# A change to a kernel

A Trainium2 kernel in raw Bass. Each change is traced through the code before it is run; then its result is given, and at the end why.

## The inputs

From the reference program:

~~~python
kernel_name = 'mk_conv_seq_d4_conv_nchw1024_r4_b827c9'
~~~

The reference program's inputs, by name, type and shape:

~~~text
x: float32 [1, 256, 32, 32]
L0_conv_mask: float32 [1, 4, 8, 8]
L0_conv_w1: float32 [64, 64, 1, 1]
L0_conv_w2: float32 [64, 16, 3, 3]
L0_conv_w3: float32 [256, 16, 1, 1]
L1_conv_w1: float32 [64, 256, 1, 1]
L1_conv_gn1_scale: float32 [64]
L1_conv_gn1_bias: float32 [64]
L1_conv_w_off: float32 [27, 64, 3, 3]
L1_conv_b_off: float32 [27]
L1_conv_w2: float32 [64, 64, 3, 3]
L1_conv_gn2_scale: float32 [64]
L1_conv_gn2_bias: float32 [64]
L1_conv_w3: float32 [256, 64, 1, 1]
L1_conv_gn3_scale: float32 [256]
L1_conv_gn3_bias: float32 [256]
L2_conv_w1: float32 [64, 256, 1, 1]
L2_conv_b1: float32 [64]
L2_conv_w_off: float32 [18, 64, 3, 3]
L2_conv_b_off: float32 [18]
L2_conv_w2: float32 [64, 64, 3, 3]
L2_conv_b2: float32 [64]
L2_conv_w3: float32 [256, 64, 1, 1]
L2_conv_b3: float32 [256]
L3_conv_theta_w: float32 [16, 256]
L3_conv_theta_b: float32 [16]
L3_conv_phi_w: float32 [16, 256]
L3_conv_phi_b: float32 [16]
L3_conv_g_w: float32 [16, 256]
L3_conv_g_b: float32 [16]
L3_conv_w_w: float32 [256, 16]
L3_conv_w_b: float32 [256]
L3_conv_bn_gamma: float32 [256]
L3_conv_bn_beta: float32 [256]
~~~

## The kernel

This version passes the check below. Parts that the changes do not touch are left out, as marked.

~~~python
from contextlib import ExitStack
import concourse.bass as bass
from concourse import mybir
F32 = mybir.dt.float32
F32R = mybir.dt.float32r
I32 = mybir.dt.int32
ALU = mybir.AluOpType
ACT = mybir.ActivationFunctionType
P = 128
C = 256
CT = C // P
H = W = 32
N = H * W
HALF = N // 2
TILES = N // P
ROWS = P // W
HID = 64
TAPS = 9
DENSE = 2
GTAPS = TAPS - DENSE
PAIRS = GTAPS // 2
CHUNKS = DENSE * TILES
PARTS = [(0, 4), (4, GTAPS)]
UNITS = len(PARTS) * TILES
IDLE = [13, 6, 14, 8, 12, 8, 10, 2, 6, 2, 4, 2, 3, 3, 1, 1]
LAG = 2
BESIDE = [0, 0, 1, 1, 2, 1, 1, 2, 1, 1, 2, 1, 1, 2, 0, 0]
RESIDUAL = [1, 0, 1, 2]
AHEAD = 2
FIRST_TAP_ENDS = [sum(BESIDE[:u + 1]) >= TILES for u in range(UNITS)].index(True)
PREPARE = [(-1, -1, -1), (3, FIRST_TAP_ENDS - AHEAD, 5)]
HRING = 3
SRING = 4
CORNERS = 4
PATCH = CORNERS * HID
PW = W + 2
GROUPS0 = 4
G0 = HID // GROUPS0
D = 16
EPS = 1e-5
MAGIC = 1.5 * 2.0 ** 23
SLOT = 32
RUN = N // P
RING = 5
TPAD = H
FIRST = [("w1c", CT * G0), ("w1m", CT * GROUPS0), ("mask", 64), ("w2c", TAPS * G0),
         ("w2m", GROUPS0), ("w3c", HID), ("w3m", GROUPS0), ("ident", P)]
SECOND = [("g2", P), ("g8", P), ("base", 3 * TILES * TAPS), ("dbase", 3 * CHUNKS), ("sel", 3 * DENSE), ("ramp", W + P),
          ("b1w1", CT * HID), ("b1off", TAPS * 27), ("b1boff", 27), ("b1w2", (PAIRS + 1) * HID), ("b1wd", DENSE * HID), ("b1w3", C),
          ("gn1s", 1), ("gn1b", 1), ("gn2s", 1), ("gn2b", 1), ("gn3s", CT), ("gn3b", CT),
          ("b2w1", CT * HID), ("b2off", TAPS * 18), ("b2boff", 18), ("b2w2", (PAIRS + 1) * HID), ("b2wd", DENSE * HID), ("b2w3", C),
          ("b2b1", 1), ("b2b2", 1), ("b2b3", CT),
          ("tpgw", CT * 4 * D), ("pgb", 2 * D), ("thb", 1), ("www", C),
          ("bns", CT), ("bnb", CT)]
B_C1 = 0
B_OM = 2
B_ST = [2, 3]
B_SMALL = 3
B_OFF = 4
B_V = 0
B_D = [4, 5]
B_Y = 6
B_C3 = 4
def width(fields):
    return sum(n for _, n in fields)
def conv_chain(nc, x_in, first_in, second_in, wb_in, out):
    with ExitStack() as ctx:
        def sb(name, shape, dt=F32):
            return ctx.enter_context(nc.sbuf_tensor(name, shape, dt))
        def sem(name):
            return ctx.enter_context(nc.semaphore(name))
# ... lines 72 to 79 left out
        for tile, fields in ((first, FIRST), (second, SECOND)):
            at = 0
            for name, n in fields:
                fld[name] = tile[:, at:at + n]
                at += n
        ident = fld["ident"]
        mask_x = sb("mask_x", [HID, 8, W])
        mask = sb("mask", [P, N])
        w1bd = sb("w1bd", [P, CT, GROUPS0, G0])
        w2s = sb("w2s", [P, TAPS, 2, HID], F32R)
        w3bd = sb("w3bd", [HID, GROUPS0, HID])
        feat = sb("feat", [HID, N + RUN])
        split = sb("split", [P, PW, PW], F32R)
        offw = [sb(f"offw{b}", [P, TAPS, 4, SLOT], F32R) for b in range(2)]
        om_sb = sb("om_sb", [2 * SLOT, N])
        om_split = sb("om_split", [P, N], F32R)
        m0 = sb("m0", [P, N])
        hid = 3 * [sb("hid", [HID, N])]
        feat_t = sb("feat_t", [P, RUN + 1, HID])
        bias_pos = [sb(f"bias_pos{b}", [P, 3, TILES, TAPS]) for b in range(2)]
        pos = sb("pos", [P, 3, TILES * TAPS])
        low = sb("low", [P, 2, TILES * TAPS])
        row_y = sb("row_y", [P, TILES * TAPS])
        dist = sb("dist", [P, 2, TILES * TAPS])
        absd = sb("absd", [P, 2, 2, TILES * TAPS])
        hat = sb("hat", [P, 2, 2, TILES * TAPS])
        sig = sb("sig", [P, TILES * TAPS])
        corner_w = sb("corner_w", [P, TILES * TAPS * CORNERS])
        hat_m = sb("hat_m", [P, 2, TILES * TAPS])
        idx = [sb(f"idx{b}", [P, TILES * TAPS], I32) for b in range(2)]
        G = sb("G", [P, RING, GTAPS, PATCH])
        GW = sb("GW", [P, CORNERS, GTAPS, HID])
        GA = sb("GA", [P, 2, GTAPS, HID])
        GS = sb("GS", [P, 2, GTAPS, HID])
# ... lines 114 to 116 left out
        V = sb("V", [P, TILES, DENSE, HID])
# ... lines 118 to 126 left out
        S = [S_own[:], x0[:, 0, :], x0[:, 1, :], mask[:]]
        sT = sb("sT", [P, 2, PAIRS + 1, P])
        st = sb("st", [P, CT, 2, 6])
        mv = sb("mv", [P, CT, 2])
        gm = sb("gm", [P, CT, 2])
        var = sb("var", [P, CT])
        rstd = sb("rstd", [P, CT])
        sc = sb("sc", [P, CT])
        nb = sb("nb", [P, CT])
        zeros = sb("zeros", [P, P])
        warm = sb("warm", [TPAD, 1])
        half_neg = sb("half_neg", [P, CT])
        pgT = feat[0:2 * D]
        pg = sb("pg", [P, TILES, 2 * D])
        th = sb("th", [2 * D, N])
        mt = sb("mt", [D, D])
        at_w = sb("at_w", [D + 1, C])
        ps = ctx.enter_context(nc.psum_tensor("ps", [P, 8, 512], F32))
        table = [nc.dram_tensor(f"table{b}", (TPAD + N, PATCH), F32, kind="Internal").ap()
                 for b in range(2)]
        s_first, s_second, s_wb = sem("s_first"), sem("s_second"), sem("s_wb")
        s_x = [sem(f"s_x{t}") for t in range(CT)]
        s_zero = sem("s_zero")
        s_const = sem("s_const")
        s_wbd = sem("s_wbd")
        s_masked = sem("s_masked")
        s_low = sem("s_low")
        s_d = sem("s_d")
# ... lines 155 to 172 left out
        s_sb = sem("s_sb")
        s_tr = sem("s_tr")
        s_om = sem("s_om")
        s_ftA, s_ftD = sem("s_ftA"), sem("s_ftD")
        s_tab = [sem(f"s_tab{b}") for b in range(2)]
        s_pos, s_idx, s_dist, s_abs = sem("s_pos"), sem("s_idx"), sem("s_dist"), sem("s_abs")
        s_hat, s_sig, s_w4 = sem("s_hat"), sem("s_sig"), sem("s_w4")
        s_gather = [[[sem(f"s_gather{b}_{t}_{part}") for part in range(len(PARTS))]
                     for t in range(TILES)] for b in range(2)]
        s_gw = sem("s_gw")
# ... lines 183 to 207 left out
        block = ctx.enter_context(nc.Block())
        def half(ap, h):
            return ap[:, h * HALF:(h + 1) * HALF]
        def half_rows(h):
            return slice(1 + h * H // 2, 1 + (h + 1) * H // 2)
        def as_rows(ap):
            return ap.rearrange("p (y x) -> p y x", x=W)
        def quarter(m, h):
            return ps[:, B_C3 + 2 * m + h, :]
        def chunks_at(u):
            return range(sum(BESIDE[:u]), sum(BESIDE[:u + 1]))
        def prepared_at(u, b):
            return [(i, axis) for i in range(DENSE) for axis in range(3 - b)
                    if PREPARE[i][axis] == u]
        QUARTERS = [(h, m) for h in range(2) for m in range(CT)]
        LAST_QUARTERS = [(0, 1), (0, 0), (1, 0), (1, 1)]
        order = [(b, i, axis, h) for b in range(2) for i in range(DENSE)
                 for axis in range(0, 3 - b, 2) for h in range(2)]
        def turn(*which):
            return order.index(which) % len(B_D), order.index(which) // len(B_D)
        def table_view(tab, row, side):
            return tab[row:row + N, side * P:(side + 1) * P].rearrange("(p j) e -> p j e", j=RUN)
        def table_source():
            ap = feat_t[:, 0:RUN, :]
            return bass.AP(ap.tensor, ap.offset, [list(ap.ap[0]), [HID, RUN], [1, 2 * HID]])
        @block.sync
        def _(sp):
            sp.dma_start(first[:], first_in).then_inc(s_first, 16)
            sp.dma_start(x0[:, 1, :], x_in[1]).then_inc(s_x[1], 16)
            sp.dma_start(second[:], second_in).then_inc(s_second, 16)
            sp.dma_start(at_w[D:D + 1, :], wb_in).then_inc(s_wb, 16)
            sp.wait_ge(s_zero, 1)
            for b in range(2):
                sp.dma_start(table[b][0:TPAD, 0:P], zeros[0:TPAD]).then_inc(s_tab[b], 16)
                sp.dma_start(table[b][N:N + TPAD, P:PATCH], zeros[0:TPAD]).then_inc(s_tab[b], 16)
            for b in range(2):
                sp.wait_ge(s_ftA, b + 1)
                sp.wait_ge(s_ftD, b + 1)
                sp.dma_start(table_view(table[b], TPAD, 0), table_source()).then_inc(s_tab[b], 16)
            for h, m in QUARTERS:
                sp.wait_ge(s_yo[m], h + 1)
                sp.dma_start(half(out[m], h), half(yo[:, m, :], h)).then_inc(s_out, 16)
            sp.wait_ge(s_out, 16 * len(QUARTERS))
        @block.gpsimd
        def _(pool):
            pool.memset(zeros[:], 0.0).then_inc(s_zero, 1)
            pool.memset(split[:].bitcast(F32), 0.0).then_inc(s_const, 1)
            for b in range(2):
                pool.memset(offw[b][:].bitcast(F32), 0.0).then_inc(s_const, 1)
            pool.memset(feat[:, N:], 0.0).then_inc(s_const, 1)
            pool.memset(half_neg[:], -0.5).then_inc(s_const, 1)
            pool.memset(th[:], 1.0).then_inc(s_const, 1)
            def power(norm, p, m):
                pool.wait_ge(s_var, norm)
                pool.tensor_tensor(rstd[0:p, 0:m], var[0:p, 0:m], half_neg[0:p, 0:m],
                                   ALU.pow).then_inc(s_pow, 1)
            def gathers(b):
                pool.wait_ge(s_tab[b], 64)
                for t in range(TILES):
                    done = b * TILES + t
                    if t % (TILES // 2) == 0:
                        pool.wait_ge(s_idx, 2 * b + t // (TILES // 2) + 1)
                    if done >= RING:
                        pool.wait_ge(s_gw, len(PARTS) * (done - RING + 1))
                    for k in range(GTAPS):
                        n = t * TAPS + k
                        pool.indirect_dma_start(
                            out=G[:, done % RING, k, :], out_offset=None, in_=table[b],
                            in_offset=bass.IndirectOffsetOnAxis(ap=idx[b][:, n:n + 1], axis=0),
                        ).then_inc(s_gather[b][t][int(k >= PARTS[1][0])], 16)
            power(1, HID, 1)
            gathers(0)
            power(2, HID, 1)
            power(3, P, CT)
            gathers(1)
            power(4, P, CT)
        @block.vector
        def _(dve):
            steps = [0]
            bias_steps = [0]
            def then(ins):
                steps[0] += 1
                ins.then_inc(s_d, 1)
                dve.wait_ge(s_d, steps[0])
            def channel_stats(norm, p, m):
                for i in range(m):
                    then(dve.bn_aggr(mv[0:p, i, :], st[0:p, i, :, :].rearrange("p a b -> p (a b)")))
                for i in range(m):
                    ins = dve.scalar_tensor_tensor(out=mv[0:p, i, 1:2], in0=mv[0:p, i, 0:1],
                                                   scalar=mv[0:p, i, 0:1], in1=mv[0:p, i, 1:2],
                                                   op0=ALU.mult, op1=ALU.add)
                    ins.then_inc(s_mv, 1) if i == m - 1 else then(ins)
            def scale_bias(norm, p, m, mean, gamma, beta):
                then(dve.tensor_scalar(nb[0:p, 0:m], mean, -1.0, None, ALU.mult))
                dve.wait_ge(s_pow, norm)
                then(dve.tensor_tensor(sc[0:p, 0:m], rstd[0:p, 0:m], gamma, ALU.mult))
                for i in range(m):
                    dve.scalar_tensor_tensor(out=nb[0:p, i:i + 1], in0=nb[0:p, i:i + 1],
                                             scalar=sc[0:p, i:i + 1], in1=beta[:, i:i + 1],
                                             op0=ALU.mult, op1=ALU.add).then_inc(s_sb, 1)
                bias_steps[0] += m
                dve.wait_ge(s_sb, bias_steps[0])
            def group_norm(norm, p, m, gamma, beta):
                dve.wait_ge(s_gm, norm)
                then(dve.tensor_copy(gm[0:p, 0:m, :],
                                     ps[0:p, B_OM, 0:2 * m].rearrange("p (m s) -> p m s", s=2)))
                for i in range(m):
                    then(dve.scalar_tensor_tensor(out=var[0:p, i:i + 1], in0=gm[0:p, i, 0:1],
                                                  scalar=gm[0:p, i, 0:1], in1=gm[0:p, i, 1:2],
                                                  op0=ALU.mult, op1=ALU.subtract))
                dve.tensor_scalar(var[0:p, 0:m], var[0:p, 0:m], -1.0, EPS, ALU.mult,
                                  ALU.add).then_inc(s_var, 1)
                scale_bias(norm, p, m, gm[0:p, 0:m, 0], gamma, beta)
# ... lines 321 to 336 left out
            dve.tensor_tensor(w2s[:, :, 1], w2, w2s[:, :, 0].bitcast(F32),
                              ALU.subtract).then_inc(s_wbd, 1)
            dve.tensor_tensor(w3bd[:], fld["w3c"][0:HID, None, :].to_broadcast([HID, GROUPS0, HID]),
                              fld["w3m"][0:HID, :, None].to_broadcast([HID, GROUPS0, HID]),
# ... lines 341 to 350 left out
            for h in range(2):
                dve.wait_ge(s_hi[0], h + 1)
                dve.tensor_tensor(split[HID:P, half_rows(h), 1:1 + W], as_rows(half(m0[0:HID], h)),
                                  split[0:HID, half_rows(h), 1:1 + W].bitcast(F32),
                                  ALU.subtract).then_inc(s_lo[0], 1)
            dve.wait_ge(s_second, 16)
            base = fld["base"].rearrange("p (a t k) -> p a t k", a=3, k=TAPS)
            dve.tensor_copy(sel[:].rearrange("p d a q -> p (d a) q"),
                            fld["sel"][:, :, None].to_broadcast([P, 3 * DENSE, P])).then_inc(s_sel, 1)
            dve.tensor_copy(ramp[:], fld["ramp"][0:1, :]).then_inc(s_sel, 1)
            dbase = fld["dbase"].rearrange("p (a d t) -> p a d t", a=3, d=DENSE)
            def offset_operands(b):
                bo = fld[f"b{b + 1}boff"].rearrange("p (a k) -> p a k", k=TAPS)
                dve.tensor_tensor(dbias[b][:, 0:3 - b], dbase[:, 0:3 - b],
                                  bo[:, 0:3 - b, GTAPS:, None].to_broadcast([P, 3 - b, DENSE, TILES]),
                                  ALU.add).then_inc(s_dbias, 1)
                n = (3 - b) * TAPS
                for a in range(3 - b):
                    dve.tensor_tensor(bias_pos[b][:, a], base[:, a],
                                      bo[:, a, None, :].to_broadcast([P, TILES, TAPS]),
                                      ALU.add).then_inc(s_bpos, 1)
                w = fld[f"b{b + 1}off"].rearrange("p (t o) -> p t o", o=n)
                then(dve.tensor_copy(offw[b][:, :, 0, 0:n], w))
                dve.tensor_tensor(offw[b][:, :, 1, 0:n], w, offw[b][:, :, 0, 0:n].bitcast(F32),
                                  ALU.subtract).then_inc(s_offw, 1)
            offset_operands(0)
            for h in range(2):
                dve.wait_ge(s_low, h + 1)
                then(dve.tensor_tensor(half(m0[0:HID], h), ps[0:HID, B_OM + h, :],
                                       half(m0[0:HID], h), ALU.add))
                dve.scalar_tensor_tensor(out=half(hid[0], h), in0=half(m0[0:HID], h), scalar=0.0,
                                         in1=half(mask[0:HID], h), op0=ALU.max,
                                         op1=ALU.mult).then_inc(s_hid[0], 1)
            for q, (h, m) in enumerate(QUARTERS):
                if m:
                    dve.wait_ge(s_c3[0], q + 1)
                    dve.tensor_scalar(half(x1[:, m, :], h), quarter(m, h), 0.0, None,
                                      ALU.max).then_inc(s_xd[0], 1)
            offset_operands(1)
            def split_image(b):
                for h in range(2):
                    rows = slice(1 + h * H // 2, 1 + (h + 1) * H // 2)
                    src = as_rows(half(feat, h))
                    dve.wait_ge(s_pad[b], h + 1)
                    hi = split[0:HID, rows, 1:1 + W]
                    dve.tensor_copy(hi, src).then_inc(s_hi[b], 1)
                    dve.wait_ge(s_hi[b], h + 1)
                    dve.tensor_tensor(split[HID:P, rows, 1:1 + W], src, hi.bitcast(F32),
                                      ALU.subtract).then_inc(s_lo[b], 1)
            def sampling(b):
                axes = 3 - b
                dve.wait_ge(s_tr, b + 1)
                dve.tensor_copy(feat_t[:, RUN, :], ps[:, B_C1 + 1, 0:HID]).then_inc(s_ftD, 1)
                if b:
                    dve.wait_ge(s_w4, 1)
                if not b:
                    dve.wait_ge(s_bpos, 5)
                for h in range(2):
                    om = (ps[:, B_OM + h, 0:TILES * SLOT]
                          .rearrange("p (t s o) -> p t s o", s=2, o=SLOT))
                    tiles = slice(h * TILES // 2, (h + 1) * TILES // 2)
                    n = slice(h * TILES // 2 * TAPS, (h + 1) * TILES // 2 * TAPS)
                    dve.wait_ge(s_om, 2 * b + h + 1)
                    out_pos = pos[:, 0:axes, n].rearrange("p a (t k) -> p t a k", k=TAPS)
                    for part, other in enumerate((bias_pos[b][:, 0:axes, tiles]
                                                  .rearrange("p a t k -> p t a k"), out_pos)):
                        dve.tensor_tensor(
                            out_pos,
                            om[:, :, part, 0:axes * TAPS].rearrange("p t (a k) -> p t a k", k=TAPS),
                            other, ALU.add).then_inc(s_pos, 1)
                        dve.wait_ge(s_pos, 4 * b + 2 * h + part + 1)
                    then(dve.tensor_scalar(low[:, :, n], pos[:, 0:2, n], -0.5, 0.0, ALU.add, ALU.max))
                    then(dve.tensor_scalar(low[:, :, n], low[:, :, n], MAGIC, MAGIC + W - 2,
                                           ALU.add, ALU.min))
                    then(dve.tensor_scalar(row_y[:, n], low[:, 1, n], MAGIC - TPAD // W, float(W),
                                           ALU.subtract, ALU.mult))
                    dve.scalar_tensor_tensor(out=idx[b][:, n], in0=low[:, 0, n], scalar=MAGIC,
                                             in1=row_y[:, n], op0=ALU.subtract,
                                             op1=ALU.add).then_inc(s_idx, 1)
                for h in range(2):
                    dve.wait_ge(s_omhi, 2 * b + h + 1)
                    dve.tensor_tensor(half(om_split[2 * SLOT:], h), half(om_sb, h),
                                      half(om_split[0:2 * SLOT], h).bitcast(F32),
                                      ALU.subtract).then_inc(s_omlo, 1)
                dve.scalar_tensor_tensor(out=dist[:], in0=low[:], scalar=MAGIC, in1=pos[:, 0:2],
                                         op0=ALU.subtract, op1=ALU.subtract).then_inc(s_dist, 1)
                dve.wait_ge(s_hat, b + 1)
                hy = hat[:, :, 1, :]
                if b == 0:
                    dve.wait_ge(s_sig, 1)
                    then(dve.tensor_tensor(hat_m[:], hat[:, :, 1, :],
                                           sig[:, None, :].to_broadcast([P, 2, TILES * TAPS]), ALU.mult))
                    hy = hat_m[:]
                w4 = corner_w[:].rearrange("p (n y x) -> p n y x", x=2, y=2)
                hx = hat[:, :, 0, :]
                dve.tensor_tensor(
                    w4, hx.rearrange("p r n -> p n r")[:, :, None, :].to_broadcast([P, TILES * TAPS, 2, 2]),
                    hy.rearrange("p r n -> p n r")[:, :, :, None].to_broadcast([P, TILES * TAPS, 2, 2]),
                    ALU.mult).then_inc(s_w4, 1)
                dve.wait_ge(s_w4, b + 1)
            def modulate(i):
                dve.wait_ge(s_hx, i + 1)
                for h in range(2):
                    n, count = turn(0, i, 2, h)
                    dve.wait_ge(s_free[n], count + 1)
                dve.tensor_tensor(hat_x[:, i], hat_x[:, i], mod_x[:], ALU.mult).then_inc(s_hxm, 1)
                dve.wait_ge(s_hxm, i + 1)
            def hidden_stats(h):
                dve.wait_ge(s_c2[1], h + 1)
                then(dve.bn_stats(st[0:HID, 0, h, :], ps[0:HID, B_C1 + h, :]))
            def weigh(b):
                for h in range(2):
# ... lines 463 to 465 left out
                def product(c):
                    cd = b * CHUNKS + c
                    if c % TILES == 0:
                        if b == 0:
                            modulate(c // TILES)
                        else:
                            dve.wait_ge(s_hx, DENSE + c // TILES + 1)
                    dve.wait_ge(s_hy, cd + 1)
                    if cd >= SRING:
                        dve.wait_ge(s_dense, cd - SRING + 1)
                    dve.tensor_tensor(S[cd % SRING], hat_y[cd % HRING], hat_x[:, c // TILES],
                                      ALU.mult).then_inc(s_S, 1)
                for u in range(UNITS):
                    if u == UNITS - 1 and not b:
                        hidden_stats(0)
                    chunks = list(chunks_at(u + 1))
                    t, part = divmod(u, len(PARTS))
                    k0, k1 = PARTS[part]
                    done = b * UNITS + u
                    w = corner_w[:, (t * TAPS + k0) * CORNERS:(t * TAPS + k1) * CORNERS]
                    dve.wait_ge(s_gather[b][t][part], 16 * (k1 - k0))
                    if done >= 2:
                        dve.wait_ge(s_gs, done - 1)
                    dve.tensor_tensor(
                        GW[:, :, k0:k1].rearrange("p c k e -> p k c e"),
                        G[:, (b * TILES + t) % RING, k0:k1].rearrange("p k (c e) -> p k c e", e=HID),
                        w.rearrange("p (k c) -> p k c", c=CORNERS)[:, :, :, None]
                        .to_broadcast([P, k1 - k0, CORNERS, HID]), ALU.mult).then_inc(s_gw, 1)
                    if chunks:
                        product(chunks.pop(0))
# ... lines 496 to 533 left out
            for h in range(2):
                dve.wait_ge(s_pgm, h + 1)
                tiles = slice(h * TILES // 2, (h + 1) * TILES // 2)
                dve.tensor_tensor(pg[:, tiles], ps[:, B_OM + h, 0:TILES * D]
                                  .rearrange("p (t e) -> p t e", e=2 * D),
                                  fld["pgb"][:, None, :].to_broadcast([P, TILES // 2, 2 * D]),
                                  ALU.add).then_inc(s_pg, 1)
            dve.wait_ge(s_mtm, 1)
            dve.tensor_scalar(mt[:], ps[0:D, B_SMALL, 0:D], 1.0 / N, None, ALU.mult).then_inc(s_mt, 1)
            dve.wait_ge(s_atm, 1)
            dve.tensor_copy(at_w[0:D, :], ps[0:D, B_SMALL, 0:C]).then_inc(s_at, 1)
            for q, (h, m) in enumerate(QUARTERS):
                dve.wait_ge(s_wy, q + 1)
                then(dve.bn_stats(st[:, m, h, :], quarter(m, h)))
            for m in range(CT):
                then(dve.bn_aggr(mv[:, m, :], st[:, m, :, :].rearrange("p a b -> p (a b)")))
            dve.tensor_scalar(var[:], mv[:, :, 1], EPS, None, ALU.add).then_inc(s_var, 1)
            scale_bias(4, P, CT, mv[:, :, 0], fld["bns"], fld["bnb"])
            for h in range(2):
                dve.scalar_tensor_tensor(out=half(yo[:, 1, :], h), in0=quarter(1, h),
                                         scalar=sc[:, 1:2], in1=half(x3[:, 1, :], h),
                                         op0=ALU.mult, op1=ALU.add).then_inc(s_finD, 1)
                dve.wait_ge(s_finA, h + 1)
                dve.tensor_tensor(half(yo[:, 0, :], h), half(yo[:, 0, :], h), half(x3[:, 0, :], h),
                                  ALU.add).then_inc(s_yo[0], 1)
        @block.scalar
        def _(act):
            act.dma_start(x0[:, 0, :], x_in[0]).then_inc(s_x[0], 16)
            act.wait_ge(s_zero, 1)
            act.activation(warm[:], zeros[0:TPAD, 0:1], ACT.Sigmoid)
            act.wait_ge(s_const, 1)
            for h in range(2):
                act.wait_ge(s_masked, h + 1)
                act.activation(split[0:HID, half_rows(h), 1:1 + W], as_rows(half(m0[0:HID], h)),
                               ACT.Copy).then_inc(s_hi[0], 1)
            for h in range(2):
                act.wait_ge(s_c2[0], h + 1)
                act.activation(half(m0[0:HID], h), ps[HID:P, B_OM + h, :], ACT.Copy).then_inc(s_low, 1)
            for q, (h, m) in enumerate(QUARTERS):
                if not m:
                    act.wait_ge(s_c3[0], q + 1)
                    act.activation(half(x1[:, m, :], h), quarter(m, h), ACT.Relu).then_inc(s_xa[0], 1)
            def features(b, scale, bias):
                for h in range(2):
                    act.wait_ge(s_c1[b], h + 1)
                    act.activation(half(feat, h), ps[0:HID, B_C1 + h, :], ACT.Relu,
                                   scale=scale, bias=bias).then_inc(s_pad[b], 1)
            def sampling(b):
                act.wait_ge(s_tr, b + 1)
                act.activation(feat_t[:, 0:RUN, :], ps[:, B_C1, :].rearrange("p (j e) -> p j e", e=HID),
                               ACT.Copy).then_inc(s_ftA, 1)
                act.wait_ge(s_ftA, b + 1)
                act.wait_ge(s_ftD, b + 1)
                act.dma_start(table_view(table[b], 0, 1), table_source()).then_inc(s_tab[b], 16)
                for h in range(2):
                    act.wait_ge(s_omc, 2 * b + h + 1)
                    act.activation(half(om_sb, h), ps[0:2 * SLOT, B_OFF + h, :],
                                   ACT.Copy).then_inc(s_omA, 1)
                for h in range(2):
                    act.wait_ge(s_omA, 2 * b + h + 1)
                    act.activation(half(om_split[0:2 * SLOT], h), half(om_sb, h),
                                   ACT.Copy).then_inc(s_omhi, 1)
                if b == 0:
                    act.wait_ge(s_pos, 4)
                    act.activation(sig[:], pos[:, 2], ACT.Sigmoid).then_inc(s_sig, 1)
                act.wait_ge(s_dist, b + 1)
                for r in range(2):
                    act.activation(absd[:, r], dist[:], ACT.Abs, bias=float(r)).then_inc(s_abs, 1)
                act.wait_ge(s_abs, 2 * b + 2)
                act.activation(hat[:], absd[:], ACT.Relu, scale=-1.0, bias=1.0).then_inc(s_hat, 1)
# ... lines 604 to 618 left out
            def prepare_modulation(b, i):
                if i:
                    act.wait_ge(s_hxm, i)
                for h in range(2):
                    n, count = turn(b, i, 2, h)
                    act.wait_ge(s_full[n], count + 1)
                    act.activation(half(mod_x, h), ps[:, B_D[n], :], ACT.Sigmoid,
                                   bias=dbias[b][:, 2, i, 0:1]).then_inc(s_free[n], 1)
            def prepare(b, u):
                for i, axis in prepared_at(u, b):
                    if axis == 0:
                        prepare_x(b, i)
                    if axis == 2:
                        prepare_modulation(b, i)
# ... lines 633 to 645 left out
            def hidden(h):
                act.wait_ge(s_c2[2], h + 1)
                act.activation(half(hid[2], h), ps[0:HID, B_C1 + h, :], ACT.Relu,
                               bias=fld["b2b2"][0:HID]).then_inc(s_hid[2], 1)
            def result(h):
                act.wait_ge(s_c3[2], LAST_QUARTERS.index((h, 0)) + 1)
                act.activation(half(x3[:, 0, :], h), quarter(0, h), ACT.Relu,
                               bias=fld["b2b3"][:, 0:1]).then_inc(s_xa[2], 1)
            def phi_g(h):
                act.wait_ge(s_tpg, h + 1)
                act.activation(half(pgT, h), ps[2 * D:4 * D, B_C1 + h, :], ACT.Copy).then_inc(s_pgT, 1)
            def samples(b):
                act.wait_ge(s_dbias, 2)
# ... lines 659 to 677 left out
            for q, (h, m) in enumerate(QUARTERS):
                act.wait_ge(s_t[1], q + 1)
                act.activation(half(x2[:, m, :], h), half(x2[:, m, :], h), ACT.Relu,
                               bias=nb[:, m:m + 1]).then_inc(s_xd[1] if m else s_xa[1], 1)
            features(2, 1.0, fld["b2b1"][0:HID])
            sampling(1)
# ... lines 684 to 693 left out
            for h in range(2):
# ... lines 695 to 697 left out
                act.activation(half(yo[:, 1, :], h), half(yo[:, 1, :], h), ACT.Identity,
                               bias=nb[:, 1:2]).then_inc(s_yo[1], 1)
        @block.tensor
        def _(pe):
            def keep_clock(bank, n, operand=ident):
                for _ in range(n):
                    pe.matmul(ps[:, bank, 0:P], operand, operand, start=True, stop=True)
            def conv1(b, weights, src, ready):
                m = weights.shape[2]
                for h in range(2):
                    for t in range(CT):
                        pe.wait_ge(ready[t], h + 1)
                        mm = pe.matmul(ps[0:m, B_C1 + h, :], weights[:, t, :], half(src[:, t, :], h),
                                       start=(t == 0), stop=(t == CT - 1))
                    mm.then_inc(s_c1[b], 1)
            def residual(src, quarters):
                for h, m in quarters:
                    pe.matmul(quarter(m, h), ident, half(src[:, m, :], h), start=True, stop=False)
            def conv3(b, weights, start):
                for h in range(2):
                    pe.wait_ge(s_hid[b], h + 1)
                    for m in range(CT):
                        pe.matmul(quarter(m, h), weights[:, m * P:(m + 1) * P], half(hid[b], h),
                                  start=start, stop=True).then_inc(s_c3[b], 1)
            def group_stats(norm, p, m, matrix):
                pe.wait_ge(s_mv, norm)
                pe.matmul(ps[0:p, B_OM, 0:2 * m], matrix[0:p, 0:p],
                          mv[0:p, 0:m, :].rearrange("p m s -> p (m s)"),
                          start=True, stop=True).then_inc(s_gm, 1)
            def features(b):
                pe.wait_ge(s_pad[b + 1], 2)
                for j in range(RUN + 1):
                    tr = pe.transpose(ps[:, B_C1 + j // RUN, (j % RUN) * HID:(j % RUN + 1) * HID],
                                      feat[:, j:j + (P - 1) * RUN + 1:RUN], ident[0:HID, 0:HID])
                tr.then_inc(s_tr, 1)
                keep_clock(7, IDLE[10 + b])
                pe.wait_ge(s_offw, b + 1)
                def to_pixels(h):
                    pe.wait_ge(s_omA, 2 * b + h + 1)
                    for t in range(TILES // 2):
                        om = pe.transpose(ps[:, B_OM + h, t * 2 * SLOT:(t + 1) * 2 * SLOT],
                                          half(om_sb, h)[:, t * P:(t + 1) * P],
                                          ident[0:2 * SLOT, 0:2 * SLOT])
                    om.then_inc(s_om, 1)
                for h in range(2):
                    for k in range(TAPS):
                        if h == 0 and k % 6 == 0:
                            pe.wait_ge(s_lo[b + 1], k // 6 + 1)
                        r = h * H // 2 + k // 3
                        om = pe.matmul(ps[:, B_OFF + h, :],
                                       offw[b][:, k].rearrange("p s o -> p (s o)"),
                                       split[:, r:r + H // 2, k % 3:k % 3 + W],
                                       start=(k == 0), stop=(k == TAPS - 1))
                        if h and k == 3:
                            to_pixels(0)
                    om.then_inc(s_omc, 1)
                to_pixels(1)
            def last_conv3(h, m):
                pe.wait_ge(s_hid[2], h + 1)
                pe.matmul(quarter(m, h), fld["b2w3"][0:HID, m * P:(m + 1) * P], half(hid[2], h),
                          start=False, stop=True).then_inc(s_c3[2], 1)
            def deform(b, weights, dense_weights):
                w = weights.rearrange("p (q o) -> p q o", o=HID)
                for h in range(2):
                    for t in range(4):
                        mm = pe.matmul(ps[:, B_V + h, t * P:(t + 1) * P],
                                       feat[:, (4 * h + t) * P:(4 * h + t + 1) * P],
                                       dense_weights[0:HID, :], start=True, stop=True)
                    mm.then_inc(s_V, 1)
                def positions(u):
                    for i, axis in prepared_at(u, b):
                        for h in range(2):
                            if axis == 1:
                                dst, full = ps[:, B_Y + h, :], s_y
                                if b + i:
                                    pe.wait_ge(s_ny, b * CHUNKS + i * TILES)
                            else:
                                n, count = turn(b, i, axis, h)
                                dst, full = ps[:, B_D[n], :], s_full[n]
                                if count:
                                    pe.wait_ge(s_free[n], count)
                            mm = pe.matmul(dst, sel[:, i, axis, :], half(om_split, h),
                                           start=True, stop=(axis == 2))
                            if axis < 2:
                                own = (ramp[:, None, 0:W] if axis == 0
                                       else ramp[:, h * H // 2:(h + 1) * H // 2, None])
                                mm = pe.matmul(dst, ramp[:, W:],
                                               own.to_broadcast([1, H // 2, W]),
                                               start=False, stop=True)
                            mm.then_inc(full, 1)
                def dense(c):
                    pe.wait_ge(s_S, b * CHUNKS + c + 1)
                    for h in range(2):
                        mm = pe.matmul(ps[0:HID, B_C1 + h, :], V[:, c % TILES, c // TILES, :],
                                       half(S[(b * CHUNKS + c) % SRING], h), start=(c == 0),
                                       stop=(c == CHUNKS - 1 and h == 0))
                        if c == CHUNKS - 1 and h == 0:
                            mm.then_inc(s_c2[b + 1], 1)
                    mm.then_inc(s_dense, 1)
                def pairs(u):
                    return range(u % 2 * 2, u % 2 * 2 + 2)
                def contract(u):
                    t = u // len(PARTS)
                    pe.wait_ge(s_sT, b * UNITS + u + 1)
                    for q in pairs(u):
                        mm = pe.matmul(ps[0:HID, B_C1 + t // 4, t % 4 * P:(t % 4 + 1) * P], w[:, q, :],
                                       sT[:, t % 2, q], start=False, stop=(u == UNITS - 1 and q == PAIRS))
                    if u == UNITS - 1:
                        mm.then_inc(s_c2[b + 1], 1)
# ... lines 807 to 810 left out
                def residual_at(u):
                    i = u - (UNITS - len(RESIDUAL))
                    return QUARTERS[sum(RESIDUAL[:i]):sum(RESIDUAL[:i + 1])] if i >= 0 else []
# ... lines 814 to 841 left out
            def theta_phi_g(h):
                first = [m for half_of, m in LAST_QUARTERS if half_of == h]
                for i in first:
                    pe.wait_ge(s_xd[2] if i else s_xa[2], h + 1)
                    mm = pe.matmul(ps[0:4 * D, B_C1 + h, :], tpgw[:, i, :], half(x3[:, i, :], h),
                                   start=(i == first[0]), stop=(i == first[-1]))
                mm.then_inc(s_tpg, 1)
            def phi_g_to_pixels(h):
                pe.wait_ge(s_pgT, h + 1)
                for t in range(TILES // 2):
                    tr = pe.transpose(ps[:, B_OM + h, t * 2 * D:(t + 1) * 2 * D],
                                      half(pgT, h)[:, t * P:(t + 1) * P], ident[0:2 * D, 0:2 * D])
                tr.then_inc(s_pgm, 1)
            pe.wait_ge(s_zero, 1)
            keep_clock(7, IDLE[0], zeros[:])
            pe.wait_ge(s_first, 16)
# ... lines 858 to 939 left out
        for axis in range(3):
# ... lines 941 to 946 left out
def pack(fields, parts):
    import numpy as np
    packed = np.zeros((P, width(fields)), np.float32)
    at = 0
    for name, n in fields:
        a = parts[name]
        a = a.reshape(a.shape[0], -1)
        packed[:a.shape[0], at:at + a.shape[1]] = a
        at += n
    return packed
def lay_out(i):
    import numpy as np
    def col(v):
        return v.reshape(-1, P).T
    def twice(v):
        return np.concatenate([v, v]).reshape(P, 1)
    def taps(w):
        return np.tile(w.reshape(w.shape[0], HID, TAPS).transpose(1, 2, 0), (2, 1, 1))
    def channels(w):
        return w.reshape(w.shape[0], CT, P).transpose(2, 1, 0)
    def dense(w):
        return w.reshape(HID, HID, TAPS)[:, :, GTAPS:].transpose(1, 2, 0)
    def pairs(w):
        w = w.reshape(HID, HID, TAPS).transpose(2, 1, 0)[:GTAPS]
        w = np.concatenate([w[:-1], np.zeros_like(w[:1]), w[-1:]], 0)
        return w.reshape(PAIRS + 1, P, HID).transpose(1, 0, 2)
    def rows(v):
        return np.broadcast_to(v.reshape(1, -1), (P, v.size))
    xy = [2 * k + 1 for k in range(TAPS)] + [2 * k for k in range(TAPS)]
# ... lines 976 to 981 left out
    parts.update({
        "w1c": w1, "mask": np.tile(np.repeat(m, G0, 0), (2, 1)), "w2c": w2, "w3c": w3,
# ... lines 984 to 1002 left out
def kernel(**inputs):
# ... lines 1004 to 1009 left out
    args = [nc.dram_tensor(k, a.shape, mybir.dt.from_np(a.dtype), kind="ExternalInput").ap()
            for k, a in arrays.items()]
    out = nc.dram_tensor("out", (CT, P, N), F32, kind="ExternalOutput").ap()
# ... lines 1013 to 1016 left out
~~~

## The check

Each version is built for the chip and then run in the instruction-level simulator with its race detector on. The run must end, and the outputs must be finite and agree with the reference within bounds. A version can fail by a data race, a semaphore race, a deadlock, NaN or inf, wrong values, a read of memory that it has not written, or a refusal by the build. The simulator fills memory that was never written with NaN and refuses most reads of bytes that still belong to an earlier tile.

## Change 1, to the kernel above

~~~diff
--- before.py
+++ after.py
@@ -42,7 +42,6 @@
 SLOT = 32
 RUN = N // P
 RING = 5
-TPAD = H
 FIRST = [("w1c", CT * G0), ("w1m", CT * GROUPS0), ("mask", 64), ("w2c", TAPS * G0),
          ("w2m", GROUPS0), ("w3c", HID), ("w3m", GROUPS0), ("ident", P)]
 SECOND = [("g2", P), ("g8", P), ("base", 3 * TILES * TAPS), ("dbase", 3 * CHUNKS), ("sel", 3 * DENSE), ("ramp", W + P),
@@ -95,11 +94,11 @@
         om_split = sb("om_split", [P, N], F32R)
         m0 = sb("m0", [P, N])
         hid = 3 * [sb("hid", [HID, N])]
-        feat_t = sb("feat_t", [P, RUN + 1, HID])
+        feat_t = sb("feat_t", [P, RUN, 2, HID])
         bias_pos = [sb(f"bias_pos{b}", [P, 3, TILES, TAPS]) for b in range(2)]
         pos = sb("pos", [P, 3, TILES * TAPS])
         low = sb("low", [P, 2, TILES * TAPS])
-        row_y = sb("row_y", [P, TILES * TAPS])
+        col_x = sb("col_x", [P, TILES * TAPS])
         dist = sb("dist", [P, 2, TILES * TAPS])
         absd = sb("absd", [P, 2, 2, TILES * TAPS])
         hat = sb("hat", [P, 2, 2, TILES * TAPS])
@@ -134,7 +133,7 @@
         sc = sb("sc", [P, CT])
         nb = sb("nb", [P, CT])
         zeros = sb("zeros", [P, P])
-        warm = sb("warm", [TPAD, 1])
+        warm = sb("warm", [H, 1])
         half_neg = sb("half_neg", [P, CT])
         pgT = feat[0:2 * D]
         pg = sb("pg", [P, TILES, 2 * D])
@@ -142,7 +141,7 @@
         mt = sb("mt", [D, D])
         at_w = sb("at_w", [D + 1, C])
         ps = ctx.enter_context(nc.psum_tensor("ps", [P, 8, 512], F32))
-        table = [nc.dram_tensor(f"table{b}", (TPAD + N, PATCH), F32, kind="Internal").ap()
+        table = [nc.dram_tensor(f"table{b}", (N // 2, 2, P), F32, kind="Internal").ap()
                  for b in range(2)]
         s_first, s_second, s_wb = sem("s_first"), sem("s_second"), sem("s_wb")
         s_x = [sem(f"s_x{t}") for t in range(CT)]
@@ -225,25 +224,23 @@
                  for axis in range(0, 3 - b, 2) for h in range(2)]
         def turn(*which):
             return order.index(which) % len(B_D), order.index(which) // len(B_D)
-        def table_view(tab, row, side):
-            return tab[row:row + N, side * P:(side + 1) * P].rearrange("(p j) e -> p j e", j=RUN)
-        def table_source():
-            ap = feat_t[:, 0:RUN, :]
-            return bass.AP(ap.tensor, ap.offset, [list(ap.ap[0]), [HID, RUN], [1, 2 * HID]])
+        def table_rows(tab, part):
+            rows = tab.rearrange("r s e -> (r s) e").rearrange("(p j) e -> p j e", j=RUN)
+            return rows[:, part * RUN // 2:(part + 1) * RUN // 2, :]
+        def table_source(part):
+            return (feat_t[:, part * RUN // 2:(part + 1) * RUN // 2]
+                    .rearrange("p j s e -> p j (s e)"))
         @block.sync
         def _(sp):
             sp.dma_start(first[:], first_in).then_inc(s_first, 16)
             sp.dma_start(x0[:, 1, :], x_in[1]).then_inc(s_x[1], 16)
             sp.dma_start(second[:], second_in).then_inc(s_second, 16)
             sp.dma_start(at_w[D:D + 1, :], wb_in).then_inc(s_wb, 16)
-            sp.wait_ge(s_zero, 1)
-            for b in range(2):
-                sp.dma_start(table[b][0:TPAD, 0:P], zeros[0:TPAD]).then_inc(s_tab[b], 16)
-                sp.dma_start(table[b][N:N + TPAD, P:PATCH], zeros[0:TPAD]).then_inc(s_tab[b], 16)
             for b in range(2):
                 sp.wait_ge(s_ftA, b + 1)
+                sp.dma_start(table_rows(table[b], 0), table_source(0)).then_inc(s_tab[b], 16)
                 sp.wait_ge(s_ftD, b + 1)
-                sp.dma_start(table_view(table[b], TPAD, 0), table_source()).then_inc(s_tab[b], 16)
+                sp.dma_start(table_rows(table[b], 1), table_source(1)).then_inc(s_tab[b], 16)
             for h, m in QUARTERS:
                 sp.wait_ge(s_yo[m], h + 1)
                 sp.dma_start(half(out[m], h), half(yo[:, m, :], h)).then_inc(s_out, 16)
@@ -262,7 +259,7 @@
                 pool.tensor_tensor(rstd[0:p, 0:m], var[0:p, 0:m], half_neg[0:p, 0:m],
                                    ALU.pow).then_inc(s_pow, 1)
             def gathers(b):
-                pool.wait_ge(s_tab[b], 64)
+                pool.wait_ge(s_tab[b], 32)
                 for t in range(TILES):
                     done = b * TILES + t
                     if t % (TILES // 2) == 0:
@@ -273,7 +270,7 @@
                         n = t * TAPS + k
                         pool.indirect_dma_start(
                             out=G[:, done % RING, k, :], out_offset=None, in_=table[b],
-                            in_offset=bass.IndirectOffsetOnAxis(ap=idx[b][:, n:n + 1], axis=0),
+                            in_offset=bass.IndirectOffsetOnAxis(ap=idx[b][:, n:n + 1], axis=1),
                         ).then_inc(s_gather[b][t][int(k >= PARTS[1][0])], 16)
             power(1, HID, 1)
             gathers(0)
@@ -399,8 +396,9 @@
                                       ALU.subtract).then_inc(s_lo[b], 1)
             def sampling(b):
                 axes = 3 - b
-                dve.wait_ge(s_tr, b + 1)
-                dve.tensor_copy(feat_t[:, RUN, :], ps[:, B_C1 + 1, 0:HID]).then_inc(s_ftD, 1)
+                dve.wait_ge(s_tr, 2 * b + 2)
+                dve.tensor_copy(feat_t[:, RUN // 2:].rearrange("p j s e -> p (j s e)"),
+                                ps[:, B_C1 + 1, :]).then_inc(s_ftD, 1)
                 if b:
                     dve.wait_ge(s_w4, 1)
                 if not b:
@@ -422,10 +420,10 @@
                     then(dve.tensor_scalar(low[:, :, n], pos[:, 0:2, n], -0.5, 0.0, ALU.add, ALU.max))
                     then(dve.tensor_scalar(low[:, :, n], low[:, :, n], MAGIC, MAGIC + W - 2,
                                            ALU.add, ALU.min))
-                    then(dve.tensor_scalar(row_y[:, n], low[:, 1, n], MAGIC - TPAD // W, float(W),
+                    then(dve.tensor_scalar(col_x[:, n], low[:, 0, n], MAGIC, float(H),
                                            ALU.subtract, ALU.mult))
-                    dve.scalar_tensor_tensor(out=idx[b][:, n], in0=low[:, 0, n], scalar=MAGIC,
-                                             in1=row_y[:, n], op0=ALU.subtract,
+                    dve.scalar_tensor_tensor(out=idx[b][:, n], in0=low[:, 1, n], scalar=MAGIC,
+                                             in1=col_x[:, n], op0=ALU.subtract,
                                              op1=ALU.add).then_inc(s_idx, 1)
                 for h in range(2):
                     dve.wait_ge(s_omhi, 2 * b + h + 1)
@@ -560,7 +558,7 @@
         def _(act):
             act.dma_start(x0[:, 0, :], x_in[0]).then_inc(s_x[0], 16)
             act.wait_ge(s_zero, 1)
-            act.activation(warm[:], zeros[0:TPAD, 0:1], ACT.Sigmoid)
+            act.activation(warm[:], zeros[0:H, 0:1], ACT.Sigmoid)
             act.wait_ge(s_const, 1)
             for h in range(2):
                 act.wait_ge(s_masked, h + 1)
@@ -579,12 +577,9 @@
                     act.activation(half(feat, h), ps[0:HID, B_C1 + h, :], ACT.Relu,
                                    scale=scale, bias=bias).then_inc(s_pad[b], 1)
             def sampling(b):
-                act.wait_ge(s_tr, b + 1)
-                act.activation(feat_t[:, 0:RUN, :], ps[:, B_C1, :].rearrange("p (j e) -> p j e", e=HID),
+                act.wait_ge(s_tr, 2 * b + 1)
+                act.activation(feat_t[:, 0:RUN // 2].rearrange("p j s e -> p (j s e)"), ps[:, B_C1, :],
                                ACT.Copy).then_inc(s_ftA, 1)
-                act.wait_ge(s_ftA, b + 1)
-                act.wait_ge(s_ftD, b + 1)
-                act.dma_start(table_view(table[b], 0, 1), table_source()).then_inc(s_tab[b], 16)
                 for h in range(2):
                     act.wait_ge(s_omc, 2 * b + h + 1)
                     act.activation(half(om_sb, h), ps[0:2 * SLOT, B_OFF + h, :],
@@ -726,10 +721,14 @@
                           start=True, stop=True).then_inc(s_gm, 1)
             def features(b):
                 pe.wait_ge(s_pad[b + 1], 2)
-                for j in range(RUN + 1):
-                    tr = pe.transpose(ps[:, B_C1 + j // RUN, (j % RUN) * HID:(j % RUN + 1) * HID],
-                                      feat[:, j:j + (P - 1) * RUN + 1:RUN], ident[0:HID, 0:HID])
-                tr.then_inc(s_tr, 1)
+                for j in range(RUN):
+                    for side in range(2):
+                        at = (2 * j + side) % RUN * HID
+                        own = (feat[:, side:side + N].rearrange("c (q j x) -> c j x q", q=4, j=RUN)[:, j])
+                        tr = pe.transpose(ps[:, B_C1 + j // (RUN // 2), at:at + HID], own,
+                                          ident[0:HID, 0:HID])
+                    if j % (RUN // 2) == RUN // 2 - 1:
+                        tr.then_inc(s_tr, 1)
                 keep_clock(7, IDLE[10 + b])
                 pe.wait_ge(s_offw, b + 1)
                 def to_pixels(h):
~~~

### Trace

1. Hunks in diff order.
- `TPAD` goes; `warm` and its source slice use `H`, also 32.
- `feat_t` grows from [P,9,64] to [P,8,2,64]. `row_y` becomes `col_x`, same size.
- Each DRAM table becomes (512,2,128) instead of (1056,256).
- `table_view` and the overlapping `table_source` become `table_rows` and `table_source(part)`.
- SP: the zero-pad DMAs and the wait on `s_zero` go. Two DMAs per b remain, one after `s_ftA`, one after `s_ftD`.
- Pool: `s_tab` threshold 64 becomes 32; the gather axis becomes 1.
- DVE: it waits `s_tr` 2b+2 and copies all of bank 1. The index becomes y + 32x.
- ACT: it waits `s_tr` 2b+1 and copies bank 0. Its table DMA and the waits on `s_ftA` and `s_ftD` go.
- PE: 16 transposes instead of 9, with `s_tr` incremented twice per b.

2. Is the transposed pixel the one the table row needs? `feat[:, side:side+N]` is split as q=4, j=8, x=32, so pixel = 256q + 32j + x, or y = 8q + j. After `[:, j]` the order is (x, q), so the output partition is p = 4x + q. Table row 8p + j = 32x + 8q + j = 32x + y. For j=0, p=5: x=1, q=1, y=8, row 40 = 32+8. For j=7, p=127: x=31, y=31, row 1023. Side 1 adds one pixel. Its last element is feat column 1024, inside the 1032 columns and zeroed by `pool.memset(feat[:, N:], 0.0)`. The old j=8 transpose also ended at 8+127*8 = 1024. The mapping is right.

3. Do the PSUM columns fit? `at = (2*j+side) % 8 * 64`: j=0 gives 0 and 64, j=3 gives 384 and 448, ending at 512. j=4 wraps to 0 in bank 1, j=7 ends at 512. The bank 0 flattening (j s e) has 4*2*64 = 512 elements and matches `feat_t[:, 0:4]`; bank 1 matches `feat_t[:, 4:]`. Each transpose stays in one bank. Clearing bits does not erase finished data, and nothing accumulates here.

4. Is the operand legal? `own` is [64, 32, 4] with free steps 1 and 256, 128 columns in all. Partitions come from dim 0, as the Trainium skill's SBUF page requires ("An operand's partitions come from dim 0 alone"). Whether the builder's transpose takes a 3-D input is not printed. No refusal can be derived from the lines.

5. Are the table DMAs complete? Part 0 covers j 0..3 and part 1 covers j 4..7 of rows 8p+j, so all 1024 rows are written. Source and destination are both [128,4,128]. Each posts 16 on `s_tab[b]`, total 32, and pool waits for 32. Only the full total passes that wait, so both have landed.

6. Does the gather read the right bytes? `low` is clamped to 0..30 on both axes. Start index = 32x+y, at most 990. One unit on axis 1 of (512,2,128) is 128 elements. The destination holds 256, so rows i and i+1: (y,x), (y,x+1), (y+1,x), (y+1,x+1). `corner_w` is laid out n, y, x with x fastest, the same order. Row 991 is the last read. The unused x=31 neighbours never enter. How the builder sizes an axis-1 gather is not printed; the shape with 256 elements per outer row agrees with the destination.

7. Semaphore `s_tr`: PE posts at j=3 and j=7, values 1,2 for b=0 and 3,4 for b=1. ACT waits 1 and 3, DVE 2 and 4. One engine posts all of them. ACT reads bank 0 while PE writes bank 1, so the banks are separate.

8. Is `feat_t` overwritten in b=1 while the b=0 table DMAs read it? Pool needs `s_tab[0]` at 32 before any gather, DVE waits for `s_gather[0]`, and later b=0 work hangs on DVE's products. The reuse is ordered.

9. Removed waits: ACT had `act.wait_ge(s_ftA, b + 1)` and `act.wait_ge(s_ftD, b + 1)` before the `om_sb` copies that post `s_omA`. PE waits `s_omA` in `to_pixels`. Formerly, therefore, PE leaving `features(b)` knew that DVE had finished its read of bank 1. What supplies that now?

10. The next user of bank 1 is the start of `deform`: `pe.matmul(ps[:, B_V + h, t * P:(t + 1) * P], ...)` with B_V = 0. h=0 writes bank 0, h=1 bank 1. No wait stands before it in the printed start of `deform`.
For bank 0, the ACT read `ps[:, B_C1, :]` precedes the `om_sb` activation on ACT's FIFO, and PE waits on that later completion. Bank 0 is closed.
For bank 1, the reader is DVE: `dve.tensor_copy(feat_t[:, RUN // 2:]..., ps[:, B_C1 + 1, :]).then_inc(s_ftD, 1)`. `features` on PE waits on `s_pad`, `s_offw`, `s_lo` and `s_omA`. `s_pad` and `s_omA` come from ACT, whose printed chain no longer includes `s_ftD`. `s_lo[b+1]` comes from `split_image`, which has no `s_tr` wait. `s_offw` is earlier still. No printed edge runs from the DVE read to the V write.

11. Could something later close it? `om_split`'s lower half needs `s_omlo`, posted by DVE after the copy, but its consumer `positions` is defined in `deform` after the V matmuls, so a wait placed with it comes too late. The caller of `deform` and the rest of `deform` are left out; a wait between the two calls is not visible. In time, 18 conv matmuls separate the transposes from V, yet that is not an order. The Trainium skill's PSUM page states that engines meeting in one bank and quadrant collide and that the chip does not arbitrate.

12. Other lost waits: SP's `s_zero` guarded only the pad DMAs. `zeros` and `warm` keep ACT's own wait. SBUF growth is 1792 bytes per partition, and the total cannot be formed.

13. Weighing: layout, indices, counts and coverage agree. The fault found is the lost `s_ftD` to `s_omA` chain, leaving PE's V write into bank 1 unordered against DVE's now eight times wider read of it. It occurs on each b. Secondary doubts are the 3-D transpose operand and the axis-1 gather. The forecast is a data race on PSUM bank 1, unless an unprinted wait before `deform` closes it.

Verdict before the run: it fails with a data race (chance of passing: 38 in 100).

### Result

The version was refused by the build.

~~~text
AssertionError: matmul: the stationary operand (lhsT) lowers to [[1032, 64], [1, 32], [256, 4]], which must be a [K, M] pattern with exactly one free dimension (got 3 dims including the partition dim); slice or rearrange lhsT so its free dims merge (the compiler back end: "RHS AP can only have one free dimension")
  line 1012, in kernel: conv_chain(nc, *args, out)
  line 695, in conv_chain: @block.tensor
  line 884, in _: features(0)
  line 728, in features: tr = pe.transpose(ps[:, B_C1 + j // (RUN // 2), at:at + HID], own,
~~~

## Trying a fix

The message rejects the stationary operand of `pe.transpose`: beyond `[1032, 64]` it has two free dimensions, `[1, 32]` for x and `[256, 4]` for q. Change 1's new `own` selects x and y = 8q + j; steps 1 and 256 cannot merge. The repair needs 128 pixels at one step, with every pixel still reaching row 32x + y. Contiguous chunks `j * P + side` give partition 32r + x and y = 4j + r. Since r and x are not one DRAM step, each partition block r gets its own DMA: eight per table, hence count 128. This avoids rewriting `feat`, which other readers share. Step 10's unordered bank 1 reuse is mended too: V matmuls wait for `s_ftA` and `s_ftD`.

~~~diff
--- before.py
+++ after.py
@@ -225,9 +225,9 @@
         def turn(*which):
             return order.index(which) % len(B_D), order.index(which) // len(B_D)
-        def table_rows(tab, part):
-            rows = tab.rearrange("r s e -> (r s) e").rearrange("(p j) e -> p j e", j=RUN)
-            return rows[:, part * RUN // 2:(part + 1) * RUN // 2, :]
-        def table_source(part):
-            return (feat_t[:, part * RUN // 2:(part + 1) * RUN // 2]
+        def table_rows(tab, part, r):
+            rows = tab.rearrange("r s e -> (r s) e").rearrange("(x j y) e -> y x j e", j=RUN, y=ROWS)
+            return rows[r, :, part * RUN // 2:(part + 1) * RUN // 2, :]
+        def table_source(part, r):
+            return (feat_t[r * W:(r + 1) * W, part * RUN // 2:(part + 1) * RUN // 2]
                     .rearrange("p j s e -> p j (s e)"))
         @block.sync
@@ -239,7 +239,9 @@
             for b in range(2):
                 sp.wait_ge(s_ftA, b + 1)
-                sp.dma_start(table_rows(table[b], 0), table_source(0)).then_inc(s_tab[b], 16)
+                for r in range(ROWS):
+                    sp.dma_start(table_rows(table[b], 0, r), table_source(0, r)).then_inc(s_tab[b], 16)
                 sp.wait_ge(s_ftD, b + 1)
-                sp.dma_start(table_rows(table[b], 1), table_source(1)).then_inc(s_tab[b], 16)
+                for r in range(ROWS):
+                    sp.dma_start(table_rows(table[b], 1, r), table_source(1, r)).then_inc(s_tab[b], 16)
             for h, m in QUARTERS:
                 sp.wait_ge(s_yo[m], h + 1)
@@ -260,5 +262,5 @@
                                    ALU.pow).then_inc(s_pow, 1)
             def gathers(b):
-                pool.wait_ge(s_tab[b], 32)
+                pool.wait_ge(s_tab[b], 2 * ROWS * 16)
                 for t in range(TILES):
                     done = b * TILES + t
@@ -725,5 +727,5 @@
                     for side in range(2):
                         at = (2 * j + side) % RUN * HID
-                        own = (feat[:, side:side + N].rearrange("c (q j x) -> c j x q", q=4, j=RUN)[:, j])
+                        own = feat[:, j * P + side:(j + 1) * P + side]
                         tr = pe.transpose(ps[:, B_C1 + j // (RUN // 2), at:at + HID], own,
                                           ident[0:HID, 0:HID])
@@ -759,4 +761,5 @@
                 w = weights.rearrange("p (q o) -> p q o", o=HID)
                 for h in range(2):
+                    pe.wait_ge(s_ftD if h else s_ftA, b + 1)
                     for t in range(4):
                         mm = pe.matmul(ps[:, B_V + h, t * P:(t + 1) * P],
~~~

Each stationary slice now has one free step over 128 columns, ending at column 1025 of 1032. Eight disjoint DMAs cover rows 32x + 4j + r, and 8 × 16 equals the pool threshold 128. The added PE waits follow posted `s_tr` increments, so they close no cycle. What remains open is the axis-1 indirect gather, which the refusal may have hidden, and omitted code that may rely on the old waits. The known faults are closed, so passing is likelier than not. Chance of passing: 76 in 100.

The patched version passed the check.

The run confirms the operand with one free dimension, the row mapping over eight DMAs and the axis-1 gather; the patched version was not run on a chip. The patch cures the build fault, and the layout and smaller table stay. It gives up the two 128-partition DMAs per table for eight of 32 partitions. "ending at column 1025 of 1032": the last column is 1024. Whether the bank waits are needed rests partly on left-out lines, and they were not tested alone; step 10 already orders bank 0.

## Why change 1 failed

The rule comes from the message: the stationary operand of a plain matmul (no DoubleRow) must lower to a [K, M] pattern with exactly one free dimension, and the data operand of `pe.transpose` is the stationary one. Before the change, `feat[:, j:j + (P - 1) * RUN + 1:RUN]` kept it: a single free dimension of 128 elements at step 8. The change's `own` has two free dimensions, `[1, 32]` and `[256, 4]`, which do not merge.

On a chip. The build refuses this version, so no program exists and nothing reaches a chip.

The trace in hindsight. Step 4 had the place and the right shape with its steps, but closed with "No refusal can be derived from the lines". It tested only the partition rule and left the number of free dimensions of the stationary operand open. That the two steps cannot fold shows before any run; the limit itself is stated only by the message.

The race of steps 9 to 11 is a likely second fault that was never run by itself; the left-out lines could hold a wait that orders it. In the passing kernel before the change, ACT's `act.wait_ge(s_ftD, b + 1)` ahead of the copies that post `s_omA` protected bank 1. The patched version orders it with `pe.wait_ge(s_ftD if h else s_ftA, b + 1)` in `deform`. Its pass does not show that the wait was needed.

Step 13 ranked this race first, although a refused build comes before any run. Its doubt about the 3-D transpose operand was the one that decided; its doubt about the axis-1 gather fell away with the pass. The 1792 bytes of step 12 recount correctly.

To carry over. When a change rearranges the stationary operand of a matmul, which includes the data operand of a `pe.transpose`, write out its step and count pairs and check that the free dimensions merge into one, since the message demands exactly one for the stationary operand.
